# A change to a kernel

A Trainium2 kernel in raw Bass. Each change is traced through the code before it is run; then its result is given, and at the end why.

## The inputs

The reference program's inputs, by name, type and shape:

~~~text
x: float32 [8, 128, 128]
ctx_1024: float32 [8, 77, 128]
mask_1x1xSxS2_bk1: bool [1, 1, 128, 77]
L0_attn_ln_gamma: float32 [128]
L0_attn_ln_beta: float32 [128]
L0_attn_w_qkv: float32 [128, 384]
L0_attn_b_qkv: float32 [384]
L0_attn_w_out: float32 [128, 128]
L0_attn_b_out: float32 [128]
L0_xattn_Wq: float32 [128, 128]
L0_xattn_Wkv: float32 [128, 256]
L0_xattn_Wp: float32 [128, 128]
L0_xattn_bp: float32 [128]
L0_xattn_ln_g: float32 [8]
L0_xattn_ln_b: float32 [8]
L0_ffn_gate_w: float32 [8, 128]
L0_ffn_down_w: float32 [8, 64, 128]
L0_ffn_down_b: float32 [8, 64]
L0_ffn_up_w: float32 [8, 128, 64]
L0_ffn_up_b: float32 [8, 128]
L1_attn_ln_w: float32 [128]
L1_attn_ln_b: float32 [128]
L1_attn_r_w1: float32 [128, 64]
L1_attn_r_b1: float32 [64]
L1_attn_r_w2: float32 [64, 1]
L1_attn_r_b2: float32 [1]
L1_attn_Wq: float32 [128, 128]
L1_attn_bq: float32 [128]
L1_attn_Wk: float32 [128, 128]
L1_attn_bk: float32 [128]
L1_attn_Wv: float32 [128, 128]
L1_attn_bv: float32 [128]
L1_attn_Wo: float32 [128, 128]
L1_attn_bo: float32 [128]
L1_attn_in_w: float32 [128, 512]
L1_attn_conv_w: float32 [256, 4]
L1_attn_conv_b: float32 [256]
L1_attn_xproj_w: float32 [256, 40]
L1_attn_dt_w: float32 [8, 256]
L1_attn_dt_b: float32 [256]
L1_attn_A_log: float32 [256, 16]
L1_attn_Dp: float32 [256]
L1_attn_out_w: float32 [256, 128]
L1_xattn_W_q: float32 [128, 128]
L1_xattn_W_k: float32 [128, 128]
L1_xattn_W_v: float32 [128, 128]
L1_xattn_W_o: float32 [128, 128]
L1_ffn_gate_w: float32 [128, 8]
L1_ffn_Wg: float32 [8, 128, 256]
L1_ffn_Wu: float32 [8, 128, 256]
L1_ffn_Wd: float32 [8, 256, 128]
~~~

## The kernel

This version passes the check below. Parts that the changes do not touch are left out, as marked.

~~~python
from contextlib import ExitStack
import math
import numpy as np
import concourse.bass as bass
from concourse import mybir
F32 = mybir.dt.float32
BF16 = mybir.dt.bfloat16
U8 = mybir.dt.uint8
ALU = mybir.AluOpType
ACT = mybir.ActivationFunctionType
AX = mybir.AxisListType
B, T, D = 8, 128, 128
H, HD = 16, 8
G = 4
J = H // G
NU = B * G
NC = 77
VW = 32
HB = B // 2
E0, BN = 8, 64
KSEL = T // 4
TS = T - KSEL
DC, DS, DTR = 4, 16, 8
DIN = 2 * D
NH = DIN // 128
E1, IW = 8, 256
NI = IW // 128
EPS = 1e-5
MASKED = -1e30
class Ring:
    def __init__(self, banks, full, copied, jobs):
        self.banks, self.full, self.copied, self.jobs = banks, full, copied, jobs
        self.index = {name: n for n, name in enumerate(jobs)}
        self.filled = self.emptied = 0
    def fill(self, pe, name):
        n, size = self.filled, len(self.banks)
        assert self.jobs[n] == name, (self.jobs[n], name)
        if n >= size:
            pe.wait_ge(self.copied, n - size + 1)
        self.filled += 1
        return self.banks[n % size]
    def take(self, reader, name):
        n = self.emptied
        assert self.jobs[n] == name, (self.jobs[n], name)
        reader.wait_ge(self.full, n + 1)
        self.emptied += 1
        return self.banks[n % len(self.banks)]
    def wait_copied(self, eng, *names):
        eng.wait_ge(self.copied, max(self.index[n] for n in names) + 1)
    def drain(self, pe):
        if self.filled:
            pe.wait_ge(self.copied, self.filled)
class Count:
    def __init__(self, sem):
        self.sem, self.n = sem, 0
    def then(self, ins):
        ins.then_inc(self.sem, 1)
        self.n += 1
        return self.n
# ... lines 60 to 82 left out
        self.rstd_ready = sem(f"{name}_rstd_ready")
        self.x_ready = sem(f"{name}_x_ready")
        self.xb_ready = sem(f"{name}_xb_ready")
ACT_JOBS = (["ctxT.0", "ctxT.1", "W5T", "k5.0", "k5.1", "x0T.0", "x0T.1", "q1.0", "k1.0", "q1.1", "k1.1"]
            + ["x1T.0", "x1T.1", "k2.0", "k2.1", "down3T", "up3T", "gate3T", "xprojT", "Wdt.0", "Wdt.1", "q2T.0", "q2T.1"]
            + ["x2T.0", "x2T.1"] + [f"hid.{t}.{c}" for c in range(2) for t in range(4)]
            + ["xnT.0", "xnT.1", "router.0", "router.1", "srow.0", "srow.1", "permT.0", "permT.1", "xpT.0", "xpT.1"]
            + ["qa", "ka"] + [f"conv.{h}.{c}" for h in range(2) for c in range(2)]
            + [f"z.{h}.{c}" for h in range(2) for c in range(2)] + [f"delta.{h}.{c}" for h in range(2) for c in range(2)]
            + ["x4T.0", "x4T.1", "q5.0", "q5.1", "x5T.0", "x5T.1"])
DVE_JOBS = (["kv.0", "kv.1", "kv.2", "kv.3", "v5.0", "v5.1", "v1.0", "v1.1", "q2.0", "q2.1"]
            + ["logits8", "cT", "cexp", "up.0", "up.1"]
            + ["cumU", "va", "BC.0", "BC.1", "oaT", "dposA.0", "dposA.1", "dposS.0", "dposS.1", "dl.0", "dl.1", "logits6"])
def build(nc, a, out):
    ctx = ExitStack()
    with ctx:
        _build(nc, ctx, a, out)
def _build(nc, ctx, a, out):
    def sb(name, shape, dt=F32):
        return ctx.enter_context(nc.sbuf_tensor(name, shape, dt))
    def sem(name):
        return ctx.enter_context(nc.semaphore(name))
    PS = ctx.enter_context(nc.psum_tensor("PS", [128, 8, 512], F32))
    ident = sb("ident", [128, 128])
    identb = sb("identb", [128, 128], BF16)
    before = sb("before", [128, 128])
    after = sb("after", [128, 128])
# ... lines 110 to 114 left out
    spread8 = sb("spread8", [E0, E0 * BN])
    xprojBC = sb("xprojBC", [128, NH, 3 * 2 * DS])
    earlier = sb("earlier", [8, 8, 8])
    neg_half = sb("neg_half", [128, HB])
# ... lines 119 to 131 left out
    mask8 = sb("mask8", [128, NC], U8); maskneg = sb("maskneg", [128, NC], BF16)
    maskf = sb("maskf", [128, NC]); nmasked = sb("nmasked", [128, 1]); anykey = sb("anykey", [128, 1])
    gate3 = sb("gate3", [E0, D]); gate3T = sb("gate3T", [128, E0])
    down3 = untransposed[:, 4 * D:8 * D].rearrange("p (i n) -> p i n", i=4)
    down3T = sb("down3T", [128, 4 * 128]); downb3 = sb("downb3", [128, 4])
    up3 = untransposed[:, 8 * D:12 * D].rearrange("p (e c) -> p e c", e=E0)
    up3T = sb("up3T", [128, 4, D]); upb3 = sb("upb3", [E0, D])
    lnwb4 = sb("lnwb4", [128, 2])
    rw1 = sb("rw1", [128, D // 2]); rb1 = sb("rb1", [D // 2, 1]); rw2 = sb("rw2", [D // 2, 1]); rb2 = sb("rb2", [128, 1])
    Wqkvo4 = sb("Wqkvo4", [128, 4, D]); bqk4 = sb("bqk4", [128, 2]); bv4 = sb("bv4", [128, D])
    posbias = sb("posbias", [128, D])
    inw4 = sb("inw4", [128, 2 * DIN]); convw = sb("convw", [128, DIN, DC]); convb = sb("convb", [128, NH])
    convin = sb("convin", [128, DC, DIN])
# ... lines 145 to 150 left out
    X = [sb(f"X{i}", [128, B, D]) for i in range(2)]
    XH = sb("XH", [128, B, D])
    XB = sb("XB", [128, B, D])
    xT = sb("xT", [128, B, T])
# ... lines 155 to 163 left out
    qc = sb("qc", [128, B, D]); sq = sb("sq", [128, B, D])
    hss = sb("hss", [128, B * H]); hvar = sb("hvar", [128, B * H]); hr0 = sb("hr0", [128, B * H]); hr1 = sb("hr1", [128, B * H])
    wmean = sb("wmean", [128, 2, H])
    Eb = sb("Eb", [128, 3, J, 128]); PT = sb("PT", [128, 3, J, 128]); mx = sb("mx", [128, 3, J])
    outT = sb("outT", [128, G, 128]); rs = sb("rs", [128, 2, H]); oN = sb("oN", [128, 2, D]); oNT = sb("oNT", [128, 2, D])
    R = sb("R", [128, B, D]); st = sb("st", [128, B, 6]); mv = sb("mv", [128, B, 2]); ve = sb("ve", [128, B]); rstd = sb("rstd", [128, B])
    ld = {k: sem(f"loaded_{k}") for k in ("x0", "x1", "a1", "ctx", "l2", "l5", "l3", "l4", "ssm", "g6", "bc4")}
    experts_loaded = sem("experts_loaded")
    stored = sem("stored")
    const_ready = sem("const_ready")
    aring = Ring([0, 1, 2, 3], sem("act_bank_full"), sem("act_bank_copied"), ACT_JOBS)
    dring = Ring([4, 5, 6, 7], sem("dve_bank_full"), sem("dve_bank_copied"), DVE_JOBS)
    dve_step, act_step, pool_step = Count(sem("dve_step")), Count(sem("act_step")), Count(sem("pool_step"))
    ln_var, ln_rstd = sem("ln_var"), sem("ln_rstd")
    ev = {}
    def event(name):
        if name not in ev:
            ev[name] = sem(name)
        return ev[name]
    at1 = Attention(sem, "at1", T, 1 / math.sqrt(HD), kM1, V1, Wo1[:], XB, X[1])
    at2 = Attention(sem, "at2", NC, math.sqrt(HD), kM2, V2, Wp2[:], XB, X[0])
    at5 = Attention(sem, "at5", NC, 1 / math.sqrt(HD), kM5, V5, W5T[:, 3, :], X[0], X[1], masked=True)
    def bank4(i, p=128):
        return PS[0:p, i, :].rearrange("p (b t) -> p b t", b=4)
    x_src = a["x"].rearrange("b t d -> t b d")
    def col(ap):
        return ap.rearrange("(p o) -> p o", o=1)
    def row(ap, p=128):
        return ap.rearrange("(o n) -> o n", o=1).to_broadcast([p, ap.shape[0]])
    loads = {
# ... lines 194 to 203 left out
              + [(gbrow2[:, c, :], row(a[n])) for c, n in enumerate(("L0_xattn_ln_g", "L0_xattn_ln_b"))],
        "l5": [(W5[:, i, :], a[f"L1_xattn_W_{n}"]) for i, n in enumerate("qkvo")]
              + [(mask8[:], a["mask_1x1xSxS2_bk1"].bitcast(U8).rearrange("(q k) -> q k", k=NC))],
        "l3": [(gate3[:], a["L0_ffn_gate_w"]),
               (down3, a["L0_ffn_down_w"].rearrange("(t e) c d -> (e c) t d", e=2)),
               (downb3[:], a["L0_ffn_down_b"].rearrange("(t e) c -> (e c) t", e=2)),
               (up3, a["L0_ffn_up_w"].rearrange("e d c -> d e c")), (upb3[:], a["L0_ffn_up_b"])],
        "l4": [(lnwb4[:, 0:1], col(a["L1_attn_ln_w"])), (lnwb4[:, 1:2], col(a["L1_attn_ln_b"])),
               (rw1[:], a["L1_attn_r_w1"]), (rb1[:], col(a["L1_attn_r_b1"])), (rw2[:], a["L1_attn_r_w2"]),
               (rb2[:], row(a["L1_attn_r_b2"])),
               (bqk4[:, 0:1], col(a["L1_attn_bq"])), (bqk4[:, 1:2], col(a["L1_attn_bk"])),
               (bv4[:], row(a["L1_attn_bv"]))]
              + [(Wqkvo4[:, i, :], a[f"L1_attn_W{n}"]) for i, n in enumerate("qkvo")],
# ... lines 217 to 228 left out
    def loaded(eng, *keys):
        for k in keys:
            eng.wait_ge(ld[k], need[k])
    def load(eng, *keys):
        for k in keys:
            for dst, src in loads[k]:
                eng.dma_start(dst, src, allow_slow_non_contiguous=True).then_inc(ld[k], 16)
# ... lines 236 to 240 left out
    def spare(t):
        return t[:].rearrange("p b d -> p (b d)")[:, 0:W768]
# ... lines 243 to 246 left out
    NDA, NDB, NHS, NHC = len(dA), len(dBu), len(hst), len(hC)
# ... lines 248 to 254 left out
    PADT = DC - 1 + T
    xpT = sb("xpT", [128, B, PADT])
    hrT = big[0:D // 2, 2 * B * T:3 * B * T].rearrange("p (b t) -> p b t", b=B)
    Srow = big[:, 0:B * T].rearrange("p (b t) -> p b t", b=B)
    scol = sb("scol", [128, B]); gt = big[:, B * T:2 * B * T].rearrange("p (b t) -> p b t", b=B); eq = V2full[:, 2 * NH * W768:2 * NH * W768 + B * T].rearrange("p (b t) -> p b t", b=B)
    rank = sb("rank", [128, B]); sel = sb("sel", [128, B]); unsel = sb("unsel", [128, B]); cumU = sb("cumU", [128, B])
    pos = sb("pos", [128, B]); posa = sb("posa", [128, B])
    Perm = gt; PermT = eq
# ... lines 263 to 270 left out
    BC, BC3 = Ebflat[:, 0:W768], Ebflat[:, W768:].bitcast(BF16)[:, 0:W768]
    BCh, BCm = sqb[:, 0:W768], sqb[:, W768:2 * W768]
    dpos = qc
    hid = big[:, 0:4 * B * T].rearrange("p (t n) -> p t n", t=4)
    pooledT = sb("pooledT", [128, B])
    g8 = sb("g8", [8, 8]); m8 = sb("m8", [8, 1]); c8 = sb("c8", [8, 8]); t64 = sb("t64", [8, 8, 8]); e64 = sb("e64", [8, 8, 8])
    r8 = sb("r8", [8, 8]); cT = sb("cT", [8, 8]); cexp = sb("cexp", [128, 4, B])
    aff = sb("aff", [128, B, E1]); am = sb("am", [128, B])
    hidE = [big[:, i * NI * B * T:(i + 1) * NI * B * T].rearrange("p (i n) -> p i n", i=NI) for i in range(2)]
    Wg6 = V2full[:, 0:E1 * IW].rearrange("p (e n) -> p e n", e=E1)
    Wu6 = V2full[:, E1 * IW:2 * E1 * IW].rearrange("p (e n) -> p e n", e=E1)
    Wd6 = big[:, 2 * NI * B * T:2 * NI * B * T + E1 * NI * D].rearrange("p (e n) -> p e n", e=E1 * NI)
    silu6 = [kM2flat[:, i * 512:(i + 1) * 512] for i in range(4)]
    block = ctx.enter_context(nc.Block())
    @block.sync
    def _(sp):
        load(sp, "x0", "x1", "a1", "l3", "l4", "ssm", "bc4", "g6")
        sp.wait_ge(dring.full, dring.index["dl.1"] + 1)
        sp.dma_start(Wg6, a["L1_ffn_Wg"].rearrange("e d n -> d e n")).then_inc(experts_loaded, 16)
        sp.dma_start(Wu6, a["L1_ffn_Wu"].rearrange("e d n -> d e n")).then_inc(experts_loaded, 16)
        sp.dma_start(Wd6, a["L1_ffn_Wd"].rearrange("e (i p) d -> p (e i) d", p=128)).then_inc(experts_loaded, 16)
        for c in range(2):
            sp.wait_ge(event("out_ready"), c + 1)
            sp.dma_start(out.rearrange("b t d -> t b d")[:, c * HB:(c + 1) * HB, :],
                         X[0][:, c * HB:(c + 1) * HB, :]).then_inc(stored, 16)
        sp.wait_ge(stored, 32)
    @block.gpsimd
    def _(pool):
        P_ = nc.gpsimd
        def step(ins):
            pool.wait_ge(pool_step.sem, pool_step.then(ins))
        def affine(t, op, pattern, multiplier=1):
            return P_.affine_select(out=t, in_=t, compare_op=op, fill=1.0, base=0, pattern=pattern,
                                    channel_multiplier=multiplier)
        P_.memset(ident[:], 0.0)
        P_.memset(neg_half[:], -0.5)
        step(P_.memset(eps_col[:], EPS))
        affine(ident[:], ALU.not_equal, [[-1, 128]]).then_inc(const_ready, 1)
        pool.wait_ge(const_ready, 1)
        P_.memset(identb[:], 0.0)
        P_.memset(before[:], 0.0)
        P_.memset(after[:], 0.0)
        P_.memset(part_pick[:], 0.0)
# ... lines 314 to 316 left out
        affine(before[:], ALU.is_ge, [[1, 128]], -1)
        affine(after[:], ALU.is_ge, [[-1, 128]])
        affine(earlier[:], ALU.is_ge, [[-1, 8], [1, 8]], 0)
        P_.iota(colnum[:], pattern=[[1, 128]], base=0, channel_multiplier=0, allow_small_or_imprecise_dtypes=True)
        P_.iota(slot_base[:], pattern=[[0, 1]], base=TS, channel_multiplier=1, allow_small_or_imprecise_dtypes=True)
        P_.memset(xpT[:, :, 0:DC - 1], 0.0)
        P_.tensor_tensor(out=spread8[:].rearrange("p (e c) -> p e c", e=E0), in0=spread8[:].rearrange("p (e c) -> p e c", e=E0),
                         in1=ident[0:E0, 0:E0].rearrange("p (e o) -> p e o", o=1).to_broadcast([E0, E0, BN]), op=ALU.mult)
        for k in range(3):
            step(affine(part_pick[32 * k:32 * k + 32, :], ALU.not_equal, [[-1, 32]]))
        def value_ones(*values):
            for v in values:
                ins = P_.memset(v[:, :, :, HD:VW], 0.0)
            step(ins)
            for v in values:
                ins = P_.memset(v[:, :, :, HD:HD + 1], 1.0)
            ins.then_inc(event("v_ones"), 1)
        powers = Count(ln_rstd)
        def rstds():
            for c in range(2):
                pool.wait_ge(ln_var, powers.n + 1)
                h = slice(c * HB, (c + 1) * HB)
                powers.then(P_.tensor_tensor(out=rstd[:, h], in0=ve[:, h], in1=neg_half[:], op=ALU.pow))
        def attention_pool(at, query_jobs, meanwhile=()):
            def queries(b):
                aring.wait_copied(pool, query_jobs[b // HB])
                if b >= 2:
                    pool.wait_ge(at.scores_ready, G * (b - 1))
                P_.tensor_tensor(out=qG[:, b % 2], in0=qT[:, b, :].rearrange("p (o t) -> p o t", o=1).to_broadcast([128, G, T]),
                                 in1=groupmask[:].rearrange("p (g o) -> p g o", o=1).to_broadcast([128, G, T]), op=ALU.mult)\
                    .then_inc(at.queries_ready, 1)
# ... lines 348 to 359 left out
        def wide(bias):
            return bias[:].rearrange("p (o n) -> p o n", o=1).to_broadcast([128, B, D])
# ... lines 362 to 364 left out
        P_.tensor_tensor(out=sq[0:NC], in0=qc[0:NC], in1=qc[0:NC], op=ALU.mult).then_inc(event("k_sq"), 1)
        def residual1():
            loaded(pool, "x0", "x1", "a1")
            step(P_.tensor_tensor(out=XB[:], in0=X[0][:], in1=X[0][:], op=ALU.add))
            P_.tensor_tensor(out=XB[:], in0=XB[:], in1=wide(bo1), op=ALU.add).then_inc(at1.xb_ready, 1)
        def residual2():
            loaded(pool, "l2")
            P_.tensor_tensor(out=XB[:], in0=X[1][:], in1=wide(bp2), op=ALU.add).then_inc(at2.xb_ready, 1)
        pool.wait_ge(event("groupmask"), 1)
        attention_pool(at1, ("q1.0", "q1.1"), (residual1, lambda: value_ones(V2, V5[:])))
        dring.wait_copied(pool, "q2.0")
        pool.wait_ge(aring.full, aring.index["k2.1"] + 1)
        P_.tensor_tensor(out=sq[:, 0:HB], in0=qc[:, 0:HB], in1=qc[:, 0:HB], op=ALU.mult).then_inc(event("q_sq"), 1)
        pool.wait_ge(at1.x_ready, B)
        attention_pool(at2, ("q2T.0", "q2T.1"), (residual2,))
        loaded(pool, "ssm")
        for j in range(DC):
            P_.tensor_tensor(out=convin[:, j, :], in0=inw4[:, 0:DIN], in1=convw[:, :, j], op=ALU.mult)
        for k in range(3):
            P_.tensor_copy(xprojBC[:, :, 2 * DS * k:2 * DS * (k + 1)], xproj[:, :, DTR:])
        for h in range(NH):
            ins = P_.tensor_scalar(out=diagD[:, h, :], in0=ident[:], scalar1=Dp[:, h:h + 1], scalar2=None,
                                   op0=ALU.mult)
        ins.then_inc(event("ssm_weights"), 1)
        rstds()
        rstds()
        aring.wait_copied(pool, "qa")
        P_.tensor_tensor(out=qGa, in0=qTa.rearrange("p (o b) k -> p o b k", o=1).to_broadcast([128, G, B, KSEL]),
                         in1=groupmask[:].rearrange("p (g o q) -> p g o q", o=1, q=1).to_broadcast([128, G, B, KSEL]),
                         op=ALU.mult).then_inc(event("qa_copies"), 1)
        for n in range(NH * DS):
            s = n // NH
            pool.wait_ge(event("c_copied"), s + 1)
            pool.wait_ge(event("h_ready"), n + 1)
            if n >= NHC:
                pool.wait_ge(event("hC_used"), n - NHC + 1)
            P_.tensor_tensor(out=hC[n % NHC], in0=hst[n % NHS], in1=Csb[s % 2], op=ALU.mult)\
                .then_inc(event("hC_ready"), 1)
# ... lines 403 to 406 left out
    def _(act):
        A_ = nc.scalar.activation
        def step(ins):
            act.wait_ge(act_step.sem, act_step.then(ins))
        def copy_out(name, dst, view, func=ACT.Identity, **kw):
            A_(dst, view(aring.take(act, name)), func, **kw).then_inc(aring.copied, 1)
        def masked(name, dst, view, scale, shift):
            i = aring.take(act, name)
            for j in range(J):
                ins = A_(dst(j), view(i), ACT.Identity, scale=scale[:, j:j + 1],
                         **({"bias": shift[:, j:j + 1]} if shift is not None else {}))
            ins.then_inc(aring.copied, 1)
        def bank_full(i):
            return PS[:, i, :]
        def bank_ctx(i):
            return PS[:, i, 0:HB * NC].rearrange("p (b n) -> p b n", b=HB)
        def half(t, c):
            return t[:, c * HB:(c + 1) * HB, :]
# ... lines 425 to 448 left out
        def head_rstd(rows, ready, name):
            act.wait_ge(event(ready), 1)
            step(A_(hr0[0:rows], hss[0:rows], ACT.Ln, scale=1.0 / HD, bias=eps_col[0:rows]))
            A_(hr0[0:rows], hr0[0:rows], ACT.Exp, scale=-0.5).then_inc(event(name), 1)
# ... lines 453 to 482 left out
        for c in range(2):
            copy_out(f"x2T.{c}", half(xT, c), bank4)
        dring.wait_copied(act, "logits8")
        A_(g8[:], g8[:], ACT.Exp).then_inc(event("gate3_exp"), 1)
        for c in range(2):
# ... lines 488 to 490 left out
            copy_out(f"xnT.{c}", half(xT, c), bank4, scale=lnwb4[:, 0:1], bias=lnwb4[:, 1:2])
        for c in range(2):
            copy_out(f"router.{c}", half(hrT, c), lambda i: bank4(i, D // 2), ACT.Gelu_apprx_tanh, bias=rb1[:])
        for c in range(2):
            copy_out(f"srow.{c}", half(Srow, c), bank4, bias=rb2[:])
        for c in range(2):
            copy_out(f"permT.{c}", half(PermT, c), bank4)
        for c in range(2):
            copy_out(f"xpT.{c}", xpT[:, c * HB:(c + 1) * HB, DC - 1:], bank4, scale=lnwb4[:, 0:1], bias=lnwb4[:, 1:2])
        copy_out("qa", qTa, lambda i: PS[:, i, 0:B * KSEL].rearrange("p (b k) -> p b k", b=B), bias=bqk4[:, 0:1])
        act.wait_ge(event("small4"), 1)
        masked("ka", lambda j: kMa[:, j, :, :], lambda i: PS[:, i, 0:B * KSEL].rearrange("p (b k) -> p b k", b=B),
               headmask, mb4)
        W384 = HB * TS
        def silu(name, dst, h, c):
            kw = {"bias": convb[:, h:h + 1]} if name == "conv" else {}
            copy_out(f"{name}.{h}.{c}", dst[:, h, c * W384:(c + 1) * W384], lambda i: PS[:, i, 0:W384], ACT.Silu, **kw)
        silu("conv", xc, 0, 0)
        act.wait_ge(event("pa_shifted"), 1)
        A_(Pa, Pa, ACT.Exp, scale=1 / math.sqrt(HD)).then_inc(event("pa_exp"), 1)
# ... lines 511 to 518 left out
        for h in range(NH):
            for c in range(2):
# ... lines 521 to 523 left out
                A_(sp_relu[:, h, w], PS[:, i, 0:W384], ACT.Relu, bias=dtb[:, h:h + 1]).then_inc(aring.copied, 1)
            act.wait_ge(aring.copied, aring.emptied)
            A_(sp_exp[:, h, :], sp_abs[:, h, :], ACT.Exp, scale=-1.0).then_inc(event("sp_exp"), 1)
        for h in range(NH):
            act.wait_ge(event("sp_exp"), h + 1)
            A_(sp_log[:, h, :], sp_exp[:, h, :], ACT.Ln, bias=1.0).then_inc(event("sp_log"), 1)
        def decay(n):
            s, h = n // NH, n % NH
            if n < NH:
                act.wait_ge(event("delta_ready"), n + 1)
            if n >= NDA:
                act.wait_ge(event("h_ready"), n - NDA + 1)
            A_(dA[n % NDA].rearrange("p (b t) -> p b t", b=B)[:, :, 1:TS],
               delta[:, h, :].rearrange("p (b t) -> p b t", b=B)[:, :, 1:TS],
               ACT.Exp, scale=Aneg[:, h, s:s + 1]).then_inc(event("dA_ready"), 1)
# ... lines 539 to 568 left out
    def _(dve):
        V_ = nc.vector
        def step(ins):
            dve.wait_ge(dve_step.sem, dve_step.then(ins))
        def take(name):
            return dring.take(dve, name)
        def bank_full(i, p=128, n=512):
            return PS[0:p, i, 0:n]
        def half(t, c):
            return t[:, c * HB:(c + 1) * HB, :]
        var_sent = Count(ln_var)
        def norm_halves(src, dst, done, halves=(0, 1)):
            for c in halves:
                for b in range(c * HB, (c + 1) * HB):
                    ins = V_.bn_stats(st[:, b, :], src[:, b, :])
                step(ins)
                for b in range(c * HB, (c + 1) * HB):
                    ins = V_.bn_aggr(mv[:, b, :], st[:, b, :])
                step(ins)
                var_sent.then(V_.tensor_scalar(ve[:, c * HB:(c + 1) * HB], mv[:, c * HB:(c + 1) * HB, 1], EPS, None, ALU.add))
            for c in halves:
                dve.wait_ge(ln_rstd, var_sent.n - len(halves) + halves.index(c) + 1)
                for b in range(c * HB, (c + 1) * HB):
                    ins = V_.tensor_scalar(dst[:, b, :], src[:, b, :], mv[:, b, 0:1], rstd[:, b:b + 1],
                                           ALU.subtract, ALU.mult)
                ins.then_inc(event(done), 1)
        def centre(W, k):
            w = W.rearrange("p (h d) -> p h d", h=H)
            step(V_.tensor_reduce(wmean[:, k, :], w, axis=AX.X, op=ALU.add))
            step(V_.tensor_scalar(wmean[:, k, :], wmean[:, k, :], 1.0 / HD, None, ALU.mult))
            return V_.tensor_tensor(w, w, wmean[:, k, :].rearrange("p (h o) -> p h o", o=1).to_broadcast([128, H, HD]),
                                    ALU.subtract)
        def head_sums(rows, squares, sums):
            dve.wait_ge(event(squares), 1)
            V_.tensor_reduce(hss[0:rows], sq[0:rows].rearrange("p b (h d) -> p (b h) d", d=HD), axis=AX.X,
                             op=ALU.add).then_inc(event(sums), 1)
            dve.wait_ge(event(sums), 1)
            step(V_.tensor_scalar(hvar[0:rows], hss[0:rows], 1.0 / HD, EPS, ALU.mult, ALU.add))
        def head_scale(rows, first, done):
            dve.wait_ge(event(first), 1)
            step(V_.tensor_tensor(hr1[0:rows], hr0[0:rows], hr0[0:rows], ALU.mult))
            step(V_.tensor_tensor(hr1[0:rows], hr1[0:rows], hvar[0:rows], ALU.mult))
            step(V_.tensor_scalar(hr1[0:rows], hr1[0:rows], -0.5, 1.5, ALU.mult, ALU.add))
            step(V_.tensor_tensor(hr1[0:rows], hr1[0:rows], hr0[0:rows], ALU.mult))
            V_.tensor_tensor(sq[0:rows].rearrange("p b (h d) -> p (b h) d", d=HD),
                             qc[0:rows].rearrange("p b (h d) -> p (b h) d", d=HD),
                             hr1[0:rows].rearrange("p (n o) -> p n o", o=1).to_broadcast([rows, B * H, HD]),
                             ALU.mult).then_inc(event(done), 1)
        def attention_vector(at):
            nk = at.nk
            def scores(u):
                return PS[:, u % 3, 0:J * nk].rearrange("p (j k) -> p j k", j=J)
# ... lines 621 to 634 left out
                def row_of(lag):
                    b = (s - lag) // G
                    return b if s >= lag and (s - lag) % G == 0 and b < B else None
# ... lines 638 to 674 left out
        def wide(v, shape):
            return v.rearrange("p (b o) -> p b o", o=1).to_broadcast(shape)
# ... lines 677 to 724 left out
        attention_vector(at2)
        aring.wait_copied(dve, "x2T.1")
        step(V_.tensor_reduce(pooledT[:], xT[:], axis=AX.X, op=ALU.add))
        V_.tensor_scalar(pooledT[:], pooledT[:], 1.0 / T, None, ALU.mult).then_inc(event("pooled"), 1)
        i = take("logits8")
        step(V_.tensor_reduce(m8[:], PS[0:8, i, 0:8], axis=AX.X, op=ALU.max))
        V_.tensor_scalar(g8[:], PS[0:8, i, 0:8], m8[:], None, ALU.subtract).then_inc(dring.copied, 1)
        dve.wait_ge(event("gate3_exp"), 1)
        step(V_.tensor_reduce(m8[:], g8[:], axis=AX.X, op=ALU.add))
# ... lines 734 to 742 left out
        step(V_.tensor_scalar(r8[:], r8[:], 2.0, None, ALU.is_lt))
        step(V_.tensor_tensor(c8[:], r8[:], g8[:], ALU.mult))
        step(V_.tensor_reduce(m8[:], c8[:], axis=AX.X, op=ALU.add))
        step(V_.tensor_scalar(m8[:], m8[:], 1e-8, None, ALU.add))
        step(V_.reciprocal(m8[:], m8[:]))
        V_.tensor_scalar(c8[:], c8[:], m8[:], None, ALU.mult).then_inc(event("c8_ready"), 1)
        V_.tensor_copy(cT[:], PS[0:8, take("cT"), 0:8]).then_inc(dring.copied, 1)
        V_.tensor_copy(cexp[:], PS[:, take("cexp"), 0:4 * B].rearrange("p (t b) -> p t b", t=4)).then_inc(dring.copied, 1)
        dve.wait_ge(dring.copied, dring.emptied)
        for c in range(2):
            for t in range(4):
                aring.wait_copied(dve, f"hid.{t}.{c}")
                v = hid[:, t, c * 512:(c + 1) * 512].rearrange("p (b n) -> p b n", b=HB)
                V_.tensor_tensor(v, v, wide(cexp[:, t, c * HB:(c + 1) * HB], [128, HB, T]), ALU.mult)\
                    .then_inc(event("hid_scaled"), 1)
        for c in range(2):
            V_.tensor_tensor(half(R, c), half(X[0], c), bank4(take(f"up.{c}")), ALU.add).then_inc(dring.copied, 1)
        dve.wait_ge(dring.copied, dring.emptied)
        norm_halves(R, X[1], "x3")
        dve.wait_ge(event("x3"), 2)
        norm_halves(X[1], XH, "xh4")
        aring.wait_copied(dve, "srow.1")
        step(V_.tensor_tensor(gt, Srow, ident[:].rearrange("p (o t) -> p o t", o=1).to_broadcast([128, B, T]), ALU.mult))
        step(V_.tensor_reduce(scol[:], gt, axis=AX.X, op=ALU.add))
        V_.tensor_tensor(gt, Srow, wide(scol[:], [128, B, T]), ALU.is_gt)
        step(V_.tensor_tensor(eq, Srow, wide(scol[:], [128, B, T]), ALU.is_equal))
        step(V_.tensor_tensor(eq, eq, before[:].rearrange("p (o t) -> p o t", o=1).to_broadcast([128, B, T]), ALU.mult))
        step(V_.tensor_tensor(gt, gt, eq, ALU.add))
        step(V_.tensor_reduce(rank[:], gt, axis=AX.X, op=ALU.add))
        step(V_.tensor_scalar(sel[:], rank[:], float(KSEL), None, ALU.is_lt))
        V_.tensor_scalar(unsel[:], sel[:], -1.0, 1.0, ALU.mult, ALU.add).then_inc(event("unsel"), 1)
        V_.tensor_copy(cumU[:], PS[:, take("cumU"), 0:B]).then_inc(dring.copied, 1)
        dve.wait_ge(dring.copied, dring.emptied)
        step(V_.tensor_scalar(posa[:], cumU[:], -1.0, slot_base[:], ALU.mult, ALU.add))
        step(V_.tensor_tensor(posa[:], posa[:], sel[:], ALU.mult))
# ... lines 778 to 828 left out
        def scan(m):
            dve.wait_ge(event("dBu_ready"), m + 1)
            dve.wait_ge(event("dA_ready"), m + 1)
            if m >= NHS:
                dve.wait_ge(event("hC_ready"), m - NHS + 1)
            V_.tensor_tensor_scan(hst[m % NHS], dA[m % NDA], dBu[m % NDB], 0.0, ALU.mult, ALU.add)\
                .then_inc(event("h_ready"), 1)
# ... lines 836 to 902 left out
    def _(pe):
        M_ = nc.tensor.matmul
        def fill(ring, name):
            return ring.fill(pe, name)
        def half(t, c):
            return t[:, c * HB:(c + 1) * HB, :]
        def flat(ap):
            return ap.rearrange("p b t -> p (b t)")
        def transposes(name, srcs, rows, cols):
            i = fill(aring, name)
            for k, src in enumerate(srcs):
                ins = nc.tensor.transpose(PS[0:cols, i, k * rows:(k + 1) * rows], src, ident[0:rows, 0:rows])
            ins.then_inc(aring.full, 1)
        def product(ring, name, lhsT, rhs, rows=128, cols=512):
            i = fill(ring, name)
            M_(PS[0:rows, i, 0:cols], lhsT, rhs, start=True, stop=True).then_inc(ring.full, 1)
        def row_products(ring, name, lhsTs, rhs, rows=128, width=D):
            i = fill(ring, name)
            for k, lhsT in enumerate(lhsTs):
                ins = M_(PS[0:rows, i, k * width:(k + 1) * width], lhsT, rhs, start=True, stop=True)
            ins.then_inc(ring.full, 1)
        def x_transposed(stage, X_, ready, per_half):
            for c in range(2):
                pe.wait_ge(ready, per_half * (c + 1))
                transposes(f"{stage}.{c}", [X_[:, b, :] for b in range(c * HB, (c + 1) * HB)], 128, 128)
        def attention_tensor(at):
            nk = at.nk
            aring.drain(pe)
            dring.drain(pe)
            for s in range(-2, NU + 15):
                if s + 2 < NU:
                    u = s + 2
                    b, g = u // G, u % G
                    if u >= 3:
                        pe.wait_ge(at.shifted, u - 2)
                    if g == 0:
                        pe.wait_ge(at.queries_ready, b + 1)
                    dst = PS[:, u % 3, 0:J * nk].rearrange("p (j k) -> p j k", j=J)
                    ins = M_(dst, qG[:, b % 2, g, :], at.kM[:, :, b, :], start=True, stop=not at.masked)
                    if at.masked:
                        ins = M_(dst, identb[:], maskneg[:].rearrange("p (o k) -> p o k", o=1).to_broadcast([128, J, nk]),
                                 start=False, stop=True)
                    ins.then_inc(at.scores_ready, 1)
                def row_of(lag):
                    b = (s - lag) // G
                    return b if s >= lag and (s - lag) % G == 0 and b < B else None
                if (b := row_of(6)) is not None:
                    pe.wait_ge(at.outT_copied, b + 1)
                    for g in range(G):
                        ins = nc.tensor.transpose(PS[:, 5 + b % 2, 128 * g:128 * g + 128], outT[:, g, :], ident[:])
                    ins.then_inc(at.out_ready, 1)
                if (b := row_of(10)) is not None:
                    pe.wait_ge(at.normed, b + 1)
                    if b:
                        pe.wait_ge(at.residual_ready, b)
                    nc.tensor.transpose(PS[:, 7, 0:128], oN[:, b % 2, :], ident[:]).then_inc(at.normedT_ready, 1)
                if (b := row_of(12)) is not None:
                    pe.wait_ge(at.normedT_copied, b + 1)
                    M_(PS[:, 7, 128:256], oNT[:, b % 2, :], at.Wo, start=True, stop=True).then_inc(at.proj_ready, 1)
                if 0 <= s < NU:
                    pe.wait_ge(at.exp_ready, s + 1)
                    if s >= 2:
                        pe.wait_ge(at.probsT_copied, s - 1)
                    for j in range(J):
                        ins = nc.tensor.transpose(PS[0:nk, 3 + s % 2, 128 * j:128 * j + 128], Eb[:, s % 3, j, 0:nk], ident[:])
                    ins.then_inc(at.probsT_ready, 1)
                if 1 <= s <= NU:
                    u = s - 1
                    b, g = u // G, u % G
                    pe.wait_ge(at.probsT_copied, u + 1)
                    if g == 0 and b >= 2:
                        pe.wait_ge(at.normed, b - 1)
                    for j in range(J):
                        ins = M_(PS[32 * j:32 * j + 32, 5 + b % 2, 128 * g:128 * g + 128], at.V[0:nk, b, J * g + j, :],
                                 PT[0:nk, u % 3, j, :], start=True, stop=True)
                    ins.then_inc(at.pv_done, 1)
            pe.wait_ge(at.residual_ready, B)
# ... lines 980 to 1019 left out
        for h in range(NH):
            ins = nc.tensor.transpose(PS[0:DTR, i, h * 128:(h + 1) * 128], xproj[:, h, 0:DTR], ident[:])
        ins.then_inc(aring.full, 1)
        aring.wait_copied(pe, "xprojT")
        for h in range(NH):
            product(aring, f"Wdt.{h}", xprojT[:, h, :], dtw[:], cols=DIN)
        pe.wait_ge(event("v_ones"), 2)
        pe.wait_ge(event("qn_ready"), 1)
        for c in range(2):
            transposes(f"q2T.{c}", [sq[:, b, :] for b in range(c * HB, (c + 1) * HB)], 128, 128)
        attention_tensor(at2)
        x_transposed("x2T", X[0], at2.x_ready, HB)
        pe.wait_ge(event("pooled"), 1)
        product(dring, "logits8", pooledT[:], gate3T[:], 8, 8)
        for c in range(2):
            for t in range(4):
                product(aring, f"hid.{t}.{c}", down3T[:, t * 128:(t + 1) * 128], half(xT, c))
        pe.wait_ge(event("c8_ready"), 1)
        i = fill(dring, "cT")
        nc.tensor.transpose(PS[0:8, i, 0:8], c8[:], ident[0:8, 0:8]).then_inc(dring.full, 1)
        dring.wait_copied(pe, "cT")
        i = fill(dring, "cexp")
        for t in range(4):
            ins = M_(PS[:, i, t * B:(t + 1) * B], spread8[:, t * 128:(t + 1) * 128], cT[:], start=True, stop=True)
        ins.then_inc(dring.full, 1)
        for c in range(2):
            pe.wait_ge(event("hid_scaled"), 4 * (c + 1))
            i = fill(dring, f"up.{c}")
            for b4 in range(HB):
                b = c * HB + b4
                dst = PS[:, i, b4 * D:(b4 + 1) * D]
                for t in range(4):
                    M_(dst, hid[:, t, b * T:(b + 1) * T], up3T[:, t, :], start=(t == 0), stop=False)
                ins = M_(dst, cT[:, b:b + 1].to_broadcast([8, 128]), upb3[:], start=False, stop=True)
            ins.then_inc(dring.full, 1)
        loaded(pe, "l4")
        x_transposed("xnT", XH, event("xh4"), 1)
        for c in range(2):
            aring.wait_copied(pe, f"xnT.{c}")
            product(aring, f"router.{c}", rw1[:], half(xT, c), rows=D // 2)
        for c in range(2):
            aring.wait_copied(pe, f"router.{c}")
            product(aring, f"srow.{c}", rw2[:].to_broadcast([D // 2, 128]), half(hrT, c))
        pe.wait_ge(event("unsel"), 1)
        product(dring, "cumU", after[:], unsel[:], cols=B)
        pe.wait_ge(event("perm"), 1)
        for c in range(2):
            transposes(f"permT.{c}", [Perm[:, b, :] for b in range(c * HB, (c + 1) * HB)], 128, 128)
        for c in range(2):
            i = fill(aring, f"xpT.{c}")
            for b4 in range(HB):
                ins = M_(PS[:, i, b4 * T:(b4 + 1) * T], XH[:, c * HB + b4, :], Perm[:, c * HB + b4, :], start=True, stop=True)
            ins.then_inc(aring.full, 1)
        loaded(pe, "ssm")
        pe.wait_ge(event("ssm_weights"), 1)
        aring.wait_copied(pe, "xpT.1")
        W384 = HB * TS
        chosen = xpT[:, :, DC - 1 + TS:]
        product(aring, "qa", Wqkvo4[:, 0, :], chosen, cols=B * KSEL)
        product(aring, "ka", Wqkvo4[:, 1, :], chosen, cols=B * KSEL)
        i = fill(dring, "va")
        for b in range(B):
            n, c = b // 4, b % 4
            ins = M_(PS[32 * c:32 * c + 32, i, n * D:(n + 1) * D], chosen[:, b, :], Wqkvo4[:, 2, :], start=True, stop=True)
        ins.then_inc(dring.full, 1)
        def conv(h, c):
            i = fill(aring, f"conv.{h}.{c}")
            for j in range(DC):
                ins = M_(PS[:, i, 0:W384], convin[:, j, 128 * h:128 * h + 128],
                         xpT[:, c * HB:(c + 1) * HB, j:j + TS], start=(j == 0), stop=(j == DC - 1))
            ins.then_inc(aring.full, 1)
        conv(0, 0)
        dring.drain(pe)
        aring.wait_copied(pe, "ka")
        pe.wait_ge(event("qa_copies"), 1)
        for g in range(G):
# ... lines 1096 to 1103 left out
        for h in range(NH):
            for c in range(2):
                product(aring, f"z.{h}.{c}", inw4[:, DIN + 128 * h:DIN + 128 * h + 128],
                        xpT[:, c * HB:(c + 1) * HB, DC - 1:DC - 1 + TS], cols=W384)
        aring.wait_copied(pe, "conv.1.1")
        pe.wait_ge(event("pa_shifted"), 1)
        for c in range(2):
# ... lines 1111 to 1138 left out
        def spread(s):
            if s:
                pe.wait_ge(event("b_copied"), s)
                pe.wait_ge(event("c_copied"), s)
            for k in range(2):
                for c in range(2):
                    ins = M_(PS[:, 4 + 2 * k + c, 0:W384], part_pick[:, DS * k + s:DS * k + s + 1].to_broadcast([96, 128]),
                             BC3[:, c * W384:(c + 1) * W384], start=True, stop=True)
            ins.then_inc(event("bc_ready"), 1)
        def accumulate(s):
            for h in range(NH):
                n = NH * s + h
                pe.wait_ge(event("hC_ready"), n + 1)
                for c in range(2):
                    ins = M_(PS[:, 2 * h + c, 0:W384], ident[:], hC[n % NHC][:, c * W384:(c + 1) * W384], start=False,
                             stop=(s == DS - 1))
                ins.then_inc(event("hC_used"), 1)
# ... lines 1156 to 1200 left out
        def down(e):
            for c in range(2):
                if 2 * e + c >= 4:
                    pe.wait_ge(event("summed"), B * (e - 2) + HB * (c + 1))
                pe.wait_ge(event("hidden_ready"), NI * 2 * (e + 1))
                for b4 in range(HB):
                    b = c * HB + b4
                    for i in range(NI):
                        ins = M_(PS[:, 4 + (2 * e + c) % 4, b4 * D:(b4 + 1) * D], hidE[e % 2][:, i, b * T:(b + 1) * T],
                                 Wd6[:, NI * e + i, :], start=(i == 0), stop=(i == NI - 1))
                ins.then_inc(event("down_ready"), 1)
# ... lines 1212 to 1227 left out
_INS = [
# ... lines 1229 to 1237 left out
_SHAPE = (B, T, D)
def kernel(**inputs):
# ... lines 1240 to 1243 left out
    for name in _INS:
# ... lines 1245 to 1248 left out
        args[name] = nc.dram_tensor(f"in_{name}", x.shape, mybir.dt.from_np(x.dtype), kind="ExternalInput").ap()
    out = nc.dram_tensor("out_x", _SHAPE, F32, kind="ExternalOutput").ap()
# ... lines 1251 to 1253 left out
~~~

## The check

Each version is built for the chip and then run in the instruction-level simulator with its race detector on. The run must end, and the outputs must be finite and agree with the reference within bounds. A version can fail by a data race, a semaphore race, a deadlock, NaN or inf, wrong values, a read of memory that it has not written, or a refusal by the build. The simulator fills memory that was never written with NaN and refuses most reads of bytes that still belong to an earlier tile.

## Change 1, to the kernel above

~~~diff
--- before.py
+++ after.py
@@ -86,12 +86,12 @@
 ACT_JOBS = (["ctxT.0", "ctxT.1", "W5T", "k5.0", "k5.1", "x0T.0", "x0T.1", "q1.0", "k1.0", "q1.1", "k1.1"]
             + ["x1T.0", "x1T.1", "k2.0", "k2.1", "down3T", "up3T", "gate3T", "xprojT", "Wdt.0", "Wdt.1", "q2T.0", "q2T.1"]
             + ["x2T.0", "x2T.1"] + [f"hid.{t}.{c}" for c in range(2) for t in range(4)]
-            + ["xnT.0", "xnT.1", "router.0", "router.1", "srow.0", "srow.1", "permT.0", "permT.1", "xpT.0", "xpT.1"]
-            + ["qa", "ka"] + [f"conv.{h}.{c}" for h in range(2) for c in range(2)]
+            + ["xnT.0", "xnT.1", "router.0", "router.1", "srow.0", "srow.1", "xpT.0", "xpT.1"]
+            + ["qa", "ka", "permT.0", "permT.1"] + [f"conv.{h}.{c}" for h in range(2) for c in range(2)]
             + [f"z.{h}.{c}" for h in range(2) for c in range(2)] + [f"delta.{h}.{c}" for h in range(2) for c in range(2)]
             + ["x4T.0", "x4T.1", "q5.0", "q5.1", "x5T.0", "x5T.1"])
 DVE_JOBS = (["kv.0", "kv.1", "kv.2", "kv.3", "v5.0", "v5.1", "v1.0", "v1.1", "q2.0", "q2.1"]
-            + ["logits8", "cT", "cexp", "up.0", "up.1"]
+            + ["logits8", "cT", "cexp", "up.0", "up.1", "scol"]
             + ["cumU", "va", "BC.0", "BC.1", "oaT", "dposA.0", "dposA.1", "dposS.0", "dposS.1", "dl.0", "dl.1", "logits6"])
 def build(nc, a, out):
     ctx = ExitStack()
@@ -135,7 +135,7 @@
     down3 = untransposed[:, 4 * D:8 * D].rearrange("p (i n) -> p i n", i=4)
     down3T = sb("down3T", [128, 4 * 128]); downb3 = sb("downb3", [128, 4])
     up3 = untransposed[:, 8 * D:12 * D].rearrange("p (e c) -> p e c", e=E0)
-    up3T = sb("up3T", [128, 4, D]); upb3 = sb("upb3", [E0, D])
+    up3T = sb("up3T", [128, 4, D]); upb3 = sb("upb3", [128, D])
     lnwb4 = sb("lnwb4", [128, 2])
     rw1 = sb("rw1", [128, D // 2]); rb1 = sb("rb1", [D // 2, 1]); rw2 = sb("rw2", [D // 2, 1]); rb2 = sb("rb2", [128, 1])
     Wqkvo4 = sb("Wqkvo4", [128, 4, D]); bqk4 = sb("bqk4", [128, 2]); bv4 = sb("bv4", [128, D])
@@ -167,6 +167,7 @@
     Eb = sb("Eb", [128, 3, J, 128]); PT = sb("PT", [128, 3, J, 128]); mx = sb("mx", [128, 3, J])
     outT = sb("outT", [128, G, 128]); rs = sb("rs", [128, 2, H]); oN = sb("oN", [128, 2, D]); oNT = sb("oNT", [128, 2, D])
     R = sb("R", [128, B, D]); st = sb("st", [128, B, 6]); mv = sb("mv", [128, B, 2]); ve = sb("ve", [128, B]); rstd = sb("rstd", [128, B])
+    ve4 = sb("ve4", [128, B]); rstd4 = sb("rstd4", [128, B])
     ld = {k: sem(f"loaded_{k}") for k in ("x0", "x1", "a1", "ctx", "l2", "l5", "l3", "l4", "ssm", "g6", "bc4")}
     experts_loaded = sem("experts_loaded")
     stored = sem("stored")
@@ -207,7 +208,7 @@
         "l3": [(gate3[:], a["L0_ffn_gate_w"]),
                (down3, a["L0_ffn_down_w"].rearrange("(t e) c d -> (e c) t d", e=2)),
                (downb3[:], a["L0_ffn_down_b"].rearrange("(t e) c -> (e c) t", e=2)),
-               (up3, a["L0_ffn_up_w"].rearrange("e d c -> d e c")), (upb3[:], a["L0_ffn_up_b"])],
+               (up3, a["L0_ffn_up_w"].rearrange("e d c -> d e c")), (upb3[0:E0], a["L0_ffn_up_b"])],
         "l4": [(lnwb4[:, 0:1], col(a["L1_attn_ln_w"])), (lnwb4[:, 1:2], col(a["L1_attn_ln_b"])),
                (rw1[:], a["L1_attn_r_w1"]), (rb1[:], col(a["L1_attn_r_b1"])), (rw2[:], a["L1_attn_r_w2"]),
                (rb2[:], row(a["L1_attn_r_b2"])),
@@ -274,7 +275,7 @@
     hid = big[:, 0:4 * B * T].rearrange("p (t n) -> p t n", t=4)
     pooledT = sb("pooledT", [128, B])
     g8 = sb("g8", [8, 8]); m8 = sb("m8", [8, 1]); c8 = sb("c8", [8, 8]); t64 = sb("t64", [8, 8, 8]); e64 = sb("e64", [8, 8, 8])
-    r8 = sb("r8", [8, 8]); cT = sb("cT", [8, 8]); cexp = sb("cexp", [128, 4, B])
+    r8 = sb("r8", [8, 8]); cT = sb("cT", [128, 8]); cexp = sb("cexp", [128, 4, B])
     aff = sb("aff", [128, B, E1]); am = sb("am", [128, B])
     hidE = [big[:, i * NI * B * T:(i + 1) * NI * B * T].rearrange("p (i n) -> p i n", i=NI) for i in range(2)]
     Wg6 = V2full[:, 0:E1 * IW].rearrange("p (e n) -> p e n", e=E1)
@@ -284,7 +285,9 @@
     block = ctx.enter_context(nc.Block())
     @block.sync
     def _(sp):
-        load(sp, "x0", "x1", "a1", "l3", "l4", "ssm", "bc4", "g6")
+        load(sp, "x0", "x1", "a1")
+        sp.wait_ge(event("upb_zero"), 1)
+        load(sp, "l3", "l4", "ssm", "bc4", "g6")
         sp.wait_ge(dring.full, dring.index["dl.1"] + 1)
         sp.dma_start(Wg6, a["L1_ffn_Wg"].rearrange("e d n -> d e n")).then_inc(experts_loaded, 16)
         sp.dma_start(Wu6, a["L1_ffn_Wu"].rearrange("e d n -> d e n")).then_inc(experts_loaded, 16)
@@ -304,6 +307,7 @@
                                     channel_multiplier=multiplier)
         P_.memset(ident[:], 0.0)
         P_.memset(neg_half[:], -0.5)
+        P_.memset(upb3[:], 0.0).then_inc(event("upb_zero"), 1)
         step(P_.memset(eps_col[:], EPS))
         affine(ident[:], ALU.not_equal, [[-1, 128]]).then_inc(const_ready, 1)
         pool.wait_ge(const_ready, 1)
@@ -320,6 +324,7 @@
         P_.iota(colnum[:], pattern=[[1, 128]], base=0, channel_multiplier=0, allow_small_or_imprecise_dtypes=True)
         P_.iota(slot_base[:], pattern=[[0, 1]], base=TS, channel_multiplier=1, allow_small_or_imprecise_dtypes=True)
         P_.memset(xpT[:, :, 0:DC - 1], 0.0)
+        P_.memset(cT[:], 0.0)
         P_.tensor_tensor(out=spread8[:].rearrange("p (e c) -> p e c", e=E0), in0=spread8[:].rearrange("p (e c) -> p e c", e=E0),
                          in1=ident[0:E0, 0:E0].rearrange("p (e o) -> p e o", o=1).to_broadcast([E0, E0, BN]), op=ALU.mult)
         for k in range(3):
@@ -386,8 +391,13 @@
             ins = P_.tensor_scalar(out=diagD[:, h, :], in0=ident[:], scalar1=Dp[:, h:h + 1], scalar2=None,
                                    op0=ALU.mult)
         ins.then_inc(event("ssm_weights"), 1)
-        rstds()
-        rstds()
+        for c in range(2):
+            h = slice(c * HB, (c + 1) * HB)
+            pool.wait_ge(event("ve4_ready"), c + 1)
+            P_.tensor_tensor(out=rstd4[:, h], in0=ve4[:, h], in1=neg_half[:], op=ALU.pow).then_inc(event("rstd4_ready"), 1)
+        for c in range(2):
+            h = slice(c * HB, (c + 1) * HB)
+            P_.tensor_tensor(out=rstd[:, h], in0=ve[:, h], in1=neg_half[:], op=ALU.pow).then_inc(event("rstd3_ready"), 1)
         aring.wait_copied(pool, "qa")
         P_.tensor_tensor(out=qGa, in0=qTa.rearrange("p (o b) k -> p o b k", o=1).to_broadcast([128, G, B, KSEL]),
                          in1=groupmask[:].rearrange("p (g o q) -> p g o q", o=1, q=1).to_broadcast([128, G, B, KSEL]),
@@ -494,13 +504,13 @@
         for c in range(2):
             copy_out(f"srow.{c}", half(Srow, c), bank4, bias=rb2[:])
         for c in range(2):
-            copy_out(f"permT.{c}", half(PermT, c), bank4)
-        for c in range(2):
             copy_out(f"xpT.{c}", xpT[:, c * HB:(c + 1) * HB, DC - 1:], bank4, scale=lnwb4[:, 0:1], bias=lnwb4[:, 1:2])
         copy_out("qa", qTa, lambda i: PS[:, i, 0:B * KSEL].rearrange("p (b k) -> p b k", b=B), bias=bqk4[:, 0:1])
         act.wait_ge(event("small4"), 1)
         masked("ka", lambda j: kMa[:, j, :, :], lambda i: PS[:, i, 0:B * KSEL].rearrange("p (b k) -> p b k", b=B),
                headmask, mb4)
+        for c in range(2):
+            copy_out(f"permT.{c}", half(PermT, c), bank4)
         W384 = HB * TS
         def silu(name, dst, h, c):
             kw = {"bias": convb[:, h:h + 1]} if name == "conv" else {}
@@ -746,7 +756,7 @@
         step(V_.tensor_scalar(m8[:], m8[:], 1e-8, None, ALU.add))
         step(V_.reciprocal(m8[:], m8[:]))
         V_.tensor_scalar(c8[:], c8[:], m8[:], None, ALU.mult).then_inc(event("c8_ready"), 1)
-        V_.tensor_copy(cT[:], PS[0:8, take("cT"), 0:8]).then_inc(dring.copied, 1)
+        V_.tensor_copy(cT[0:E0], PS[0:8, take("cT"), 0:8]).then_inc(dring.copied, 1)
         V_.tensor_copy(cexp[:], PS[:, take("cexp"), 0:4 * B].rearrange("p (t b) -> p t b", t=4)).then_inc(dring.copied, 1)
         dve.wait_ge(dring.copied, dring.emptied)
         for c in range(2):
@@ -758,12 +768,28 @@
         for c in range(2):
             V_.tensor_tensor(half(R, c), half(X[0], c), bank4(take(f"up.{c}")), ALU.add).then_inc(dring.copied, 1)
         dve.wait_ge(dring.copied, dring.emptied)
-        norm_halves(R, X[1], "x3")
-        dve.wait_ge(event("x3"), 2)
-        norm_halves(X[1], XH, "xh4")
+        for c in range(2):
+            h = slice(c * HB, (c + 1) * HB)
+            for b in range(c * HB, (c + 1) * HB):
+                ins = V_.bn_stats(st[:, b, :], R[:, b, :])
+            step(ins)
+            for b in range(c * HB, (c + 1) * HB):
+                ins = V_.bn_aggr(mv[:, b, :], st[:, b, :])
+            step(ins)
+            step(V_.tensor_scalar(ve[:, h], mv[:, h, 1], EPS, None, ALU.add))
+            V_.scalar_tensor_tensor(ve4[:, h], ve[:, h], EPS, mv[:, h, 1], ALU.mult, ALU.add).then_inc(event("ve4_ready"), 1)
+        for c in range(2):
+            dve.wait_ge(event("rstd4_ready"), c + 1)
+            for b in range(c * HB, (c + 1) * HB):
+                ins = V_.tensor_scalar(XH[:, b, :], R[:, b, :], mv[:, b, 0:1], rstd4[:, b:b + 1], ALU.subtract, ALU.mult)
+            ins.then_inc(event("xh4"), 1)
+        for c in range(2):
+            dve.wait_ge(event("rstd3_ready"), c + 1)
+            for b in range(c * HB, (c + 1) * HB):
+                V_.tensor_scalar(X[1][:, b, :], R[:, b, :], mv[:, b, 0:1], rstd[:, b:b + 1], ALU.subtract, ALU.mult)
         aring.wait_copied(dve, "srow.1")
-        step(V_.tensor_tensor(gt, Srow, ident[:].rearrange("p (o t) -> p o t", o=1).to_broadcast([128, B, T]), ALU.mult))
-        step(V_.tensor_reduce(scol[:], gt, axis=AX.X, op=ALU.add))
+        V_.tensor_copy(scol[:], PS[:, take("scol"), 0:B]).then_inc(dring.copied, 1)
+        dve.wait_ge(dring.copied, dring.emptied)
         V_.tensor_tensor(gt, Srow, wide(scol[:], [128, B, T]), ALU.is_gt)
         step(V_.tensor_tensor(eq, Srow, wide(scol[:], [128, B, T]), ALU.is_equal))
         step(V_.tensor_tensor(eq, eq, before[:].rearrange("p (o t) -> p o t", o=1).to_broadcast([128, B, T]), ALU.mult))
@@ -1029,19 +1055,24 @@
             transposes(f"q2T.{c}", [sq[:, b, :] for b in range(c * HB, (c + 1) * HB)], 128, 128)
         attention_tensor(at2)
         x_transposed("x2T", X[0], at2.x_ready, HB)
+        def hidden(c, ts):
+            aring.wait_copied(pe, f"x2T.{c}")
+            for t in ts:
+                product(aring, f"hid.{t}.{c}", down3T[:, t * 128:(t + 1) * 128], half(xT, c))
+        hidden(0, (0, 1))
         pe.wait_ge(event("pooled"), 1)
         product(dring, "logits8", pooledT[:], gate3T[:], 8, 8)
-        for c in range(2):
-            for t in range(4):
-                product(aring, f"hid.{t}.{c}", down3T[:, t * 128:(t + 1) * 128], half(xT, c))
+        hidden(0, (2, 3))
+        hidden(1, (0, 1, 2))
         pe.wait_ge(event("c8_ready"), 1)
         i = fill(dring, "cT")
         nc.tensor.transpose(PS[0:8, i, 0:8], c8[:], ident[0:8, 0:8]).then_inc(dring.full, 1)
         dring.wait_copied(pe, "cT")
         i = fill(dring, "cexp")
         for t in range(4):
-            ins = M_(PS[:, i, t * B:(t + 1) * B], spread8[:, t * 128:(t + 1) * 128], cT[:], start=True, stop=True)
+            ins = M_(PS[:, i, t * B:(t + 1) * B], spread8[:, t * 128:(t + 1) * 128], cT[0:E0], start=True, stop=True)
         ins.then_inc(dring.full, 1)
+        hidden(1, (3,))
         for c in range(2):
             pe.wait_ge(event("hid_scaled"), 4 * (c + 1))
             i = fill(dring, f"up.{c}")
@@ -1050,7 +1081,7 @@
                 dst = PS[:, i, b4 * D:(b4 + 1) * D]
                 for t in range(4):
                     M_(dst, hid[:, t, b * T:(b + 1) * T], up3T[:, t, :], start=(t == 0), stop=False)
-                ins = M_(dst, cT[:, b:b + 1].to_broadcast([8, 128]), upb3[:], start=False, stop=True)
+                ins = M_(dst, cT[:, b:b + 1].to_broadcast([128, 128]), upb3[:], start=False, stop=True)
             ins.then_inc(dring.full, 1)
         loaded(pe, "l4")
         x_transposed("xnT", XH, event("xh4"), 1)
@@ -1060,11 +1091,14 @@
         for c in range(2):
             aring.wait_copied(pe, f"router.{c}")
             product(aring, f"srow.{c}", rw2[:].to_broadcast([D // 2, 128]), half(hrT, c))
+        aring.wait_copied(pe, "srow.1")
+        i = fill(dring, "scol")
+        for b in range(B):
+            ins = nc.tensor.transpose(PS[:, i, b:b + 1], Srow[0:1, b, :], ident[0:1, 0:1])
+        ins.then_inc(dring.full, 1)
         pe.wait_ge(event("unsel"), 1)
         product(dring, "cumU", after[:], unsel[:], cols=B)
         pe.wait_ge(event("perm"), 1)
-        for c in range(2):
-            transposes(f"permT.{c}", [Perm[:, b, :] for b in range(c * HB, (c + 1) * HB)], 128, 128)
         for c in range(2):
             i = fill(aring, f"xpT.{c}")
             for b4 in range(HB):
@@ -1082,6 +1116,8 @@
             n, c = b // 4, b % 4
             ins = M_(PS[32 * c:32 * c + 32, i, n * D:(n + 1) * D], chosen[:, b, :], Wqkvo4[:, 2, :], start=True, stop=True)
         ins.then_inc(dring.full, 1)
+        for c in range(2):
+            transposes(f"permT.{c}", [Perm[:, b, :] for b in range(c * HB, (c + 1) * HB)], 128, 128)
         def conv(h, c):
             i = fill(aring, f"conv.{h}.{c}")
             for j in range(DC):
~~~

### Trace

1. The hunks in order.
- Job lists: permT.0/1 move behind ka in ACT_JOBS; "scol" goes in behind up.1 in DVE_JOBS.
- upb3 becomes [128, D]; its load goes to upb3[0:E0].
- ve4 and rstd4 are added, [128, 8] each.
- cT becomes [128, 8].
- SP: waits upb_zero between a1 and l3.
- Pool: memsets of upb3 and cT; the two rstds() calls become four pow ops with rstd4_ready and rstd3_ready.
- ACT: the permT copies move behind ka.
- DVE: cT[0:E0] copy; the two norm_halves calls become one set of statistics and two applications; scol comes from PSUM.
- PE: the hid products are spread around logits8 and cT/cexp; the bias matmul contracts 128 rows; eight scol transposes are added; the permT transposes move behind va.

2. Ring order. Does each engine follow the lists?
- PE aring: srow.0, srow.1, xpT.0, xpT.1, qa, ka, permT.0, permT.1, conv.0.0. ACT takes the same order, and so does ACT_JOBS.
- Four jobs sit between srow.1 and permT.0, so permT.0 fills the bank of xpT.0 once that is copied, permT.1 that of xpT.1, and conv.0.0 that of qa. None of these copies depends on a later PE job as printed; ka waits small4, whose increment is not printed.
- PE dring: up.0 (13), up.1 (14), scol (15), cumU (16), va (17). DVE takes scol before cumU.
- The `index` lookups go by name, so `dring.index["dl.1"] + 1` moves from 26 to 27 together with the fills.

3. Every dring job after up.1 moves one bank: cumU goes from bank 7 to 4, va 4 to 5, BC.0 5 to 6, BC.1 6 to 7, oaT 7 to 4, logits6 6 to 7. Does a fixed bank number clash? `dring.drain(pe)` before the selected-token scores waits for every copy through va. `pe.wait_ge(event("pa_shifted"), 1)` stands before the next printed-out block. The spread writes all of banks 4 to 7, so it needs all dring copies whichever bank they use. The fixed banks of lines 1096 to 1103 and 1111 to 1138 are left out, so this stays a residual risk.

4. Hidden layer. Does PE order the xT reads, and can the ring lock?
- `aring.wait_copied(pe, f"x2T.{c}")` closes the reads of xT. Previously "pooled" did so.
- hid.0.0 needs q2T.0 copied and hid.1.0 needs q2T.1, both long done. Then logits8 is issued.
- hid.2.0 and hid.3.0 need x2T.0 and x2T.1. hid.0.1 needs hid.0.0 copied; ACT reaches it after `dring.wait_copied(act, "logits8")`, and DVE makes that copy from a product already issued.
- hid.2.1 needs hid.2.0. The c8 chain on DVE depends on gate3_exp, not on hid.
- hid.3.1 comes after cexp. DVE takes cT and cexp before it waits for any hid, so there is no cycle.
- The two early products write banks last used by at2. attention_tensor has waited exp_ready, probsT_copied for every unit and residual_ready B, so those banks are consumed.

5. Bias matmul over 128 rows. Are rows 8 to 127 written?
- upb3: `P_.memset(upb3[:], 0.0).then_inc(event("upb_zero"), 1)` and SP waits 1 before l3, so the DMA lands after the zeroes. The number of l3 DMAs is unchanged.
- cT: Pool zeroes all of it; DVE writes rows 0 to 7 much later. The memset has no increment of its own, but `step(affine(part_pick...` and the v_ones and xb_ready increments come later on the Pool queue, which the Trainium skill's PSUM page calls strict FIFO. Its GPSIMD page says each core takes instruction N+1 only after its share of N and an instruction completes when all eight have, so a later completion covers the memset.
- PE has waited v_ones 2 and at2 queries. DVE's at2 work consumes scores that depend on Pool queries.
- Both operands have 128 rows: `cT[:, b:b+1].to_broadcast([128, 128])` against [128, 128]. The added rows are 0 times 0. The cexp product uses cT[0:E0] against spread8's 8 rows. Shapes agree.

6. Fused norms. Is the arithmetic the same?
- x3 = (R - m)/sqrt(v + e). Its mean is 0 and its variance is v/(v + e). The second norm gives (R - m)/sqrt(v + e(v + e)).
- The code forms `ve*EPS + mv[...,1]` = e(v + e) + v. Equal up to rounding.
- ve is behind a step before the scalar_tensor_tensor reads it, and mv is behind the bn_aggr step.

7. Norm handshakes.
- DVE gives ve4_ready 1 and 2. Pool waits 1, then 2, and gives rstd4_ready 1, 2. Then it computes rstd from ve; both ve halves precede ve4_ready 2 and are completed.
- DVE waits rstd4_ready c+1, writes XH half c and increments xh4. x_transposed waits 1 and 2. Then DVE waits rstd3_ready c+1 for X[1].
- Removed waits: ln_var and ln_rstd each lose four increments on both sides (2 calls times 2 halves). `powers.n + 1` and `var_sent.n` are counters of what remains, so later pairs match.
- event("x3") disappears with its printed wait. A waiter in left-out lines would hang; none is printed.
- X[1] has no increment now. A later DVE reader is behind `dve.wait_ge(dring.copied, dring.emptied)` after the scol copy, a later instruction on the strict FIFO queue. A reader on another engine would use a later DVE signal.

8. scol. Does it give the former diagonal?
- rw2 is broadcast to 128 columns and rb2 is the same on every partition, so all rows of Srow agree. Transposing row 0 gives scol[p, b] = Srow[0, b, p], formerly Srow[p, b, p].
- Shapes: source [1, 128], identity [1, 1], output [128, 1] fp32 in a dring bank. Element 0,0 of ident is 1. The PSUM page says transposes do not convert the dtype and, for a small stack of them in one bank, nothing accumulates.
- PE waits srow.1 copied. DVE takes the bank, copies, and waits before `is_gt`. An inexact self-comparison would matter only if the transpose altered bits.
- gt is now first written by the compare itself; hid in the same bytes was consumed before up.1 was full.

9. permT moved. Perm is gt, `big[:, B*T:2*B*T]`, and PermT is eq. Can anything overwrite Perm before the later transposes?
- Before, qa's completion covered the Perm reads. Now the transposes come after qa, ka and va, while ACT writes qTa and kMa and Pool writes qGa.
- Whether those buffers lie in big's columns 1024 to 2047 is in lines 263 to 270, left out. The printed names show none there. conv's destination is covered, since conv.0.0 is filled after permT.1.
- PermT's writer waits permT full, which follows event("perm"), after DVE's last printed use of eq. Its readers are left out; waits made by name move with the index.

10. Space: cT and upb3 already reserved their columns on all 128 partitions; ve4 and rstd4 add 64 bytes. Three more semaphores net (four new, x3 gone); the total is not printed.

11. No printed line gives a fault. The riskiest access is the late read of Perm by the permT transposes; it is closed against conv by the PE order and against the rest only as far as the printed aliases go. Next come the shifted dring banks, covered by `dring.drain(pe)` and pa_shifted. The forecast is a pass; a race over Perm or a fixed bank is the main alternative.

Verdict before the run: it passes the check (chance of passing: 75 in 100).

### Result

The version passed the check.

## Why change 1 passed

A near version failed with a data race:

~~~text
RaceCondition: Single-core race (core 0)
READ(xT) without proper synchronization with prior op WRITE(xT) which is Activation instruction #218, but this READ is only synchronized with Activation instructions through #217.
Prior Instruction I-932 : ACT Activation wait:S[act_bank_full]>=24 out=[dt.float32@xT_set:[[1024, 128], [1, 512]]] in=[dt.float32@PS_set+1536:[[4096, 128], [1, 512]], 0, 1, 0] func=ActivationFunctionType.Identity  update:S[act_bank_copied]++1
[cut]
~~~

From that version to this one:

~~~diff
--- before.py
+++ after.py
@@ -1057,4 +1057,5 @@
         x_transposed("x2T", X[0], at2.x_ready, HB)
         def hidden(c, ts):
+            aring.wait_copied(pe, f"x2T.{c}")
             for t in ts:
                 product(aring, f"hid.{t}.{c}", down3T[:, t * 128:(t + 1) * 128], half(xT, c))
~~~

The easiest place to break is the early `hidden(0, (0, 1))`, now issued before `pe.wait_ge(event("pooled"), 1)`. That wait used to protect xT in the starting kernel: DVE increments `pooled` only after `aring.wait_copied(dve, "x2T.1")`.

The ring's own wait cannot replace it. hid.0.0 is job 25 of `ACT_JOBS`, so `fill` waits for `act_bank_copied` >= 22, which covers jobs only through q2T.0 (21). hid.1.0 waits for 23, through q2T.1. The copy x2T.0 is job 23 and needs 24 copies. Ring waits free a bank; they do not show that the operand has been written unless their count reaches the operand's copy.

`aring.wait_copied(pe, f"x2T.{c}")` supplies exactly that 24. The near version lacks it. Its message names an ACT copy waiting for `act_bank_full` >= 24, reading PS at +1536 (bank 3, and 23 % 4 = 3) and writing 512 columns of xT from the start: x2T.0 into half 0. The message does not name the reading instruction; by the counts it is likely hid.0.0.

The deciding rule comes from the code's counts and the message. For half 1 the line is redundant: hid.0.1 is job 29, and its fill already waits for 26 copies, past x2T.1 (24).

On a chip. No chip run of this version is shown, and a pass in the simulator leaves that open.

The trace in hindsight. The forecast was right. Step 4 decided it: "closes the reads of xT. Previously "pooled" did so", together with its ring counts for hid.0.0 and hid.1.0, is the mechanism that the near run shows. The recounted banks of step 3, the job order of step 2 and the 64 bytes of step 10 hold.

Step 11 ranked the late read of Perm above the xT read, though only the latter has a failing neighbour. Steps 3, 7 and 9 rested partly on left-out lines: fixed banks, other waiters on x3, and aliases of Perm. The pass settles those doubts for the simulator only, along with small4 in step 2.

To carry over. When a matmul is moved ahead of a wait that a different product needed, check whether that wait also ordered the matmul's own operand, and compute how many copies the ring's bank wait really covers.
